# A change to a kernel

A Trainium2 kernel in raw Bass for eight cores. Each change is traced through the code before it is run; then its result is given, and at the end why.

## The inputs

The reference program's inputs, by name, type and shape, before any split over the cores:

~~~text
x: float32 [8, 128, 256]
ctx_2048: float32 [8, 128, 256]
mask_1xSxS2_ff0: float32 [1, 128, 128]
L0_xattn_Wq: float32 [256, 2048]
L0_xattn_bq: float32 [2048]
L0_xattn_Wk: float32 [256, 512]
L0_xattn_bk: float32 [512]
L0_xattn_Wv: float32 [256, 512]
L0_xattn_bv: float32 [512]
L0_xattn_Wo: float32 [2048, 256]
L0_xattn_qn_w: float32 [128]
L0_xattn_kn_w: float32 [128]
L0_ffn_gate_weight: float32 [32, 256]
L0_ffn_gate_up_proj: float32 [32, 192, 256]
L0_ffn_down_proj: float32 [32, 256, 96]
L1_xattn_wq: float32 [256, 256]
L1_xattn_bq: float32 [256]
L1_xattn_wkv: float32 [512, 256]
L1_xattn_bkv: float32 [512]
L1_xattn_wp: float32 [256, 256]
L1_xattn_bp: float32 [256]
L1_ffn_gate_w: float32 [1024, 256]
L1_ffn_gate_b: float32 [1024]
L1_ffn_val_w: float32 [1024, 256]
L1_ffn_val_b: float32 [1024]
L1_ffn_out_w: float32 [256, 1024]
L1_ffn_out_b: float32 [256]
~~~

## The kernel

This version passes the check below. Parts that the changes do not touch are left out, as marked.

~~~python
from contextlib import ExitStack
import concourse.bass as bass
from concourse import mybir
P = 128
BANK = 512
F32 = mybir.dt.float32
F32R = mybir.dt.float32r
BF16 = mybir.dt.bfloat16
ALU = mybir.AluOpType
ACT = mybir.ActivationFunctionType
AX_X = mybir.AxisListType.X
CORES = 8
B, S, D = 8, 128, 256
KC = D // P
NH0, NKV0, HD0 = 16, 4, 128
GH = NH0 // NKV0
NE, TOPK, INTER = 32, 8, 96
THRESHOLD = 0.8
EG = 4
NG = NE // EG
GW = EG * INTER
GT = GW // P
NH1 = 16
HD1 = D // NH1
HC = P // HD1
HB = 4
VW = HD1 + 1
LAST1 = D - HB * HD1
HIDDEN = 4 * D
HALF = HIDDEN // 2
QUARTER = HIDDEN // 4
POOLS = 208
QUADRANT = 32
HT = HIDDEN // P
RND = 12582912.0
LN_EPS, RMS_EPS = 1e-5, 1e-6
WGU = 2 * KC * GW
WDN = GT * D
WM = WGU + WDN
LEAD = 4
SPLIT_DOWN = (1, 3, 4, 5, 6)
WHOLE_DOWN = tuple(g for g in range(NG) if g not in SPLIT_DOWN)
POOL_DOWN = 5
VECTOR_DOWN = tuple(g for g in SPLIT_DOWN if g != POOL_DOWN)
WARM_START, WARM_NORM, WARM_PROBS, WARM_LAST, WARM_OUT, WARM_HIDDEN = 9, 15, 2, 1, 6, 15
BQ0, BV0, QN, KN, BQ1, BK1 = (slice(a, a + n) for a, n in ((0, NH0), (16, NKV0), (20, 1), (21, 1), (22, KC), (24, KC)))
COLS = 26
BV1, BP, BG, BVAL, BO = (slice(a, a + n) for a, n in (
    (0, D), (D, D), (2 * D, HIDDEN), (2 * D + HIDDEN, HIDDEN), (2 * D + 2 * HIDDEN, D)))
ROWS = 3 * D + 2 * HIDDEN
K_MADE, K_BIASED, K_SQ, K_SUMS, K_NORM, K_SCALED, K_TURNED, K_KEPT = range(1, 9)
SIGNALS = """
x_in ctx_in cols_in mask_in bk_in wk_in wv_in gate_in wkv1_in wqp_in bias1_in wf_in0 wf_in1 wf_in2 out_stored
ident ones head_mask powers key_scale
vpe1 rstd1 xn1 x1_turned x1_kept vpe2 rstd2 xn2 x2_turned x2_kept vpe3 rstd3 vpe4 rstd4
keys0 v_made v_kept
q_made q_kept q_sq ssq q_eps q_norm scores scores_read maxima exps sums_inverted probs p_turned p_kept pv o_kept y0 x1_added
logits r_max ex comb x_hi x_lo wgu_hi wgu_lo0 wgu_lo1 wdn_hi wdn_lo wdn_lo_pool
gate_up silu gu weighed h_turned h_hi h_split h_kept down
k1_made k1_kept v1_made v1_kept v1_ready keys1
wqp_scale wqp_ready wqp_turned wqp_kept wp_split units_zeroed
wsum gamma_made gamma_ready wf_raw wf_clipped wf_ready
x3_scale x3_ready x3_turned x3_kept q1_made q1_hi q1_kept k1_split s1 s1_max s1_exp p1_turned p1_kept0 p1_kept1
pv1 o1_made o1_by_127 o_ready o_turned o1_kept out1 x2_biased x3_added
x4_ready x4_turned x4_kept mm_gate mm_val gate_b_split val_biased gate_silu
# ... lines 66 to 68 left out
def build(nc, io, out):
    with ExitStack() as ctx:
        room = ctx
        def sb(name, shape, dt=F32):
            return room.enter_context(nc.sbuf_tensor(name, shape, dt))
        psum = ctx.enter_context(nc.psum_tensor("psum", [P, 8 * BANK], F32))
        bank = [psum[:, i * BANK:(i + 1) * BANK] for i in range(8)]
        s = {n: ctx.enter_context(nc.semaphore(n)) for n in SIGNALS}
        wq_in = [ctx.enter_context(nc.semaphore(f"wq_in{g}")) for g in range(NKV0)]
        wo_in = [ctx.enter_context(nc.semaphore(f"wo_in{g}")) for g in range(NKV0)]
        wm_in = [ctx.enter_context(nc.semaphore(f"wm_in{g}")) for g in range(NG)]
# ... lines 80 to 86 left out
        wm = sb("wm", [P, NG, WM])
# ... lines 88 to 135 left out
        r_max = sb("r_max", [P, 1])
# ... lines 137 to 141 left out
        tinv = sb("tinv", [P, 2])
# ... lines 143 to 147 left out
        comb = sb("comb", [P, NE])
# ... lines 149 to 155 left out
        low = sb("low", [P, 4])
# ... lines 157 to 165 left out
        inv_unit = sb("inv_unit", [P, 1])
        unit_hi = sb("unit_hi", [P, 1], F32R)
        v1b = sb("v1b", [P, NH1, VW])
        attention1 = ctx.enter_context(ExitStack())
        room = attention1
        silu = sb("silu", [P, 2, GW])
        gu = sb("gu", [P, 3, GW])
        h0 = sb("h0", [P, 2, GW])
        h0_t = sb("h0_t", [P, 2, GW])
        rest = sb("rest", [P, NE + TOPK])
        sel = sb("sel", [P, NE])
        r_prob = sb("r_prob", [P, NE + TOPK])
        x_dq = sb("x_dq", [P, D])
        x3_t = sb("x3_t", [P, KC, S])
# ... lines 180 to 195 left out
        wgh = sb("wgh", [P, 2, WGU], F32R)
        wgl = sb("wgl", [P, 2, WGU], F32R)
# ... lines 198 to 210 left out
        units = sb("units", [P, 3 * QUADRANT])
# ... lines 212 to 220 left out
        SA, SB, TURN, QA, QB, PT, OT, ACC = 0, 7, 2, 4, 5, 6, 3, 1
        q_bank = (bank[QA], bank[QB])
        s_bank = (bank[SA], bank[SB])
        gu_bank = ((bank[3], bank[4]), (bank[5], bank[6]), (bank[7], bank[0]))
# ... lines 225 to 227 left out
        H_BANK = (0, 4, 5, 3)
        turned_quarter = lambda i: by_head(bank[H_BANK[i]][:, 0:QUARTER], QUARTER // P)
        turned_place = lambda i: hid_t[:, i * HT // 4:(i + 1) * HT // 4, :]
        LATE = 6
        def s1_parts(j):
            halves = ((s1_bank[0], 0, HB // 2), (bank[ACC], HB // 2, HB))
            return [(to[:, 0:(end - first) * S], first, end) for to, first, end in (halves if j == 0 else ((s1_bank[j], 0, HB),))]
        block = ctx.enter_context(nc.Block())
        def wait_kept(engine, g):
            if g in SPLIT_DOWN:
                engine.wait_ge(s["h_split"], SPLIT_DOWN.index(g) + 1)
            else:
                engine.wait_ge(s["h_kept"], WHOLE_DOWN.index(g) + 1)
        def turned_bank(g):
            return bank[0] if g >= LEAD and g % 2 == 0 else bank[TURN]
        def down_place(g):
            if g < LEAD:
                return wdh[:, :], wdl[:, :]
            i, half = divmod(g - LEAD, 2)
            at = slice(half * WDN, (half + 1) * WDN)
            return wgh[:, i, at], wgl[:, i, at]
        by_head = lambda a, n: a.rearrange("p (h e) -> p h e", h=n)
        spread = lambda a, n: a.rearrange("p (h o) -> p h o", o=1).broadcast_to([P, a.shape[1], n])
# ... lines 251 to 277 left out
        def _(pe):
            def turn(to, src, n, signal):
                for c in range(n):
                    last = nc.tensor.transpose(to[:, c * P:(c + 1) * P], src[:, c * P:(c + 1) * P], ident[:, :])
                last.then_inc(s[signal], 1)
            def keep_clock(n, to):
                for _ in range(n):
                    nc.tensor.matmul(to[:, 0:P], ones[:, :], ones[:, :], start=True, stop=True)
# ... lines 286 to 295 left out
            def queries(g):
                if g == 0:
                    pe.wait_ge(s["x1_kept"], 1)
                pe.wait_ge(wq_in[g], 16)
                if g >= 2:
                    pe.wait_ge(s["q_kept"], g - 1)
                for r in range(GH):
                    for c in range(KC):
                        last = nc.tensor.matmul(q_bank[g % 2][:, r * S:(r + 1) * S], wq[:, g, c, r * HD0:(r + 1) * HD0],
                                                xn_t[:, 0, c, :], start=c == 0, stop=c == KC - 1)
                last.then_inc(s["q_made"], 1)
            def values():
                pe.wait_ge(s["wv_in"], 16)
                for c in range(KC):
                    last = nc.tensor.matmul(bank[ACC], ctx_t[:, c, :], wkv0[:, 1, c, :], start=c == 0, stop=c == KC - 1)
                last.then_inc(s["v_made"], 1)
            def turn_keys():
                pe.wait_ge(s["keys0"], K_SCALED)
                turn(bank[PT], k_scaled, NKV0, "keys0")
            def sums_of_squares(g):
                pe.wait_ge(s["q_sq"], g + 1)
                if g >= 1:
                    pe.wait_ge(s["q_eps"], g)
                for r in range(GH):
                    h = g * GH + r
                    last = nc.tensor.matmul(bank[TURN][:, D + h:D + h + 1], q_sq[:, g % 2, r * S:(r + 1) * S], ones[:, 0:1],
                                            start=True, stop=True)
                last.then_inc(s["ssq"], 1)
            def scores(g):
                pe.wait_ge(s["q_kept"], g + 1)
                if g == 0:
                    pe.wait_ge(s["keys0"], K_KEPT)
                if g >= 2:
                    pe.wait_ge(s["scores_read"], g - 1)
                for r in range(GH):
                    last = nc.tensor.matmul(s_bank[g % 2][:, r * S:(r + 1) * S], q_t[:, g, r * S:(r + 1) * S],
                                            k_t[:, g * HD0:(g + 1) * HD0], start=True, stop=True)
                last.then_inc(s["scores"], 1)
            def turn_probs(g):
                pe.wait_ge(s["probs"], g + 1)
                if g >= 1:
                    pe.wait_ge(s["p_kept"], g)
                turn(bank[PT], probn[:, g % 2], GH, "p_turned")
            def attend(g):
                pe.wait_ge(s["p_kept"], g + 1)
                if g == 0:
                    pe.wait_ge(s["v_kept"], 1)
                if g >= 1:
                    pe.wait_ge(s["o_kept"], g)
                nc.tensor.matmul(bank[OT], v[:, g * HD0:(g + 1) * HD0], p_t[:, g % 2], start=True, stop=True).then_inc(s["pv"], 1)
            def out_projection(g, first, end):
                pe.wait_ge(s["o_kept"], g + 1)
                pe.wait_ge(wo_in[g], 16)
                for r in range(first, end):
                    h = g * GH + r
                    last = nc.tensor.matmul(bank[ACC][:, 0:D], o_t[:, g % 2, r * S:(r + 1) * S], wo[:, h, :],
                                            start=h == 0, stop=h == NH0 - 1)
                if end == GH:
                    last.then_inc(s["y0"], 1)
            def keys1():
                pe.wait_ge(s["wkv1_in"], 16)
                pe.wait_ge(s["q_kept"], NKV0)
                for j in range(KC):
                    for c in range(KC):
                        last = nc.tensor.matmul(bank[QA][:, j * S:(j + 1) * S], wkv1[:, c, j * P:(j + 1) * P], ctx_t[:, c, :],
                                                start=c == 0, stop=c == KC - 1)
                last.then_inc(s["k1_made"], 1)
            def values1():
                for c in range(KC):
                    last = nc.tensor.matmul(bank[QB][:, 0:D], ctx_t[:, c, :], wkv1[:, c, D:2 * D], start=c == 0, stop=c == KC - 1)
                last.then_inc(s["v1_made"], 1)
# ... lines 367 to 395 left out
            def weight_sizes():
                pe.wait_ge(s["wsum"], 3)
                pe.wait_ge(s["scores_read"], NKV0)
                nc.tensor.matmul(bank[SB][:, 0:3], ones[:, :], wsum[:, :], start=True, stop=True).then_inc(s["gamma_made"], 1)
# ... lines 400 to 415 left out
            for c in range(KC):
                last = nc.tensor.matmul(bank[TURN][:, D:D + NE], xn_t[:, 1, c, :], gate_t[:, c, :], start=c == 0, stop=c == KC - 1)
            last.then_inc(s["logits"], 1)
            def gate_up(g):
                pe.wait_ge(wm_in[g], 16)
                if g == 0:
                    pe.wait_ge(s["o_kept"], NKV0)
                    pe.wait_ge(s["k1_kept"], 1)
                if g == 1:
                    pe.wait_ge(s["v1_kept"], 1)
                    pe.wait_ge(s["wqp_kept"], 2)
                if g == 2:
                    pe.wait_ge(s["gamma_ready"], 1)
                if g >= 3:
                    pe.wait_ge(s["gu"], g - 2)
                if g >= LEAD:
                    pe.wait_ge(s["x_lo"], 1)
                    pe.wait_ge(s["wgu_lo0"], g - LEAD + 1)
                    pe.wait_ge(s["wgu_lo1"], g - LEAD + 1)
                    for half in range(2):
                        for c in range(KC):
                            at = slice((half * KC + c) * GW, (half * KC + c + 1) * GW)
                            high, low = wgh[:, g % 2, at], wgl[:, g % 2, at]
                            to = gu_bank[g % 3][half][:, 0:GW]
                            nc.tensor.matmul(to, xh[:, c, :], high, start=c == 0, stop=False)
                            nc.tensor.matmul(to, xh[:, c, :], low, start=False, stop=False)
                            last = nc.tensor.matmul(to, xl[:, c, :], high, start=False, stop=c == KC - 1)
                    last.then_inc(s["gate_up"], 1)
                    return
                for half in range(2):
                    for c in range(KC):
                        at = (half * KC + c) * GW
                        last = nc.tensor.matmul(gu_bank[g % 3][half][:, 0:GW], xn_t[:, 1, c, :], wm[:, g, at:at + GW],
                                                start=c == 0, stop=c == KC - 1)
                last.then_inc(s["gate_up"], 1)
            def turn_hidden(g):
                pe.wait_ge(s["weighed"], g + 1)
                if g == 0:
                    pe.wait_ge(s["r_max"], 1)
                    pe.wait_ge(s["ex"], 1)
                if 1 <= g < LEAD:
                    wait_kept(pe, g - 1)
                if g > LEAD:
                    wait_kept(pe, g - 2)
                turn(turned_bank(g), h0[:, g % 2], GT, "h_turned")
            def down(g):
                wait_kept(pe, g)
                to = bank[ACC][:, 0:D]
                if g not in SPLIT_DOWN:
                    for t in range(GT):
                        at = WGU + t * D
                        last = nc.tensor.matmul(to, h0_t[:, g % 2, t * P:(t + 1) * P], wm[:, g, at:at + D],
                                                start=False, stop=g == NG - 1 and t == GT - 1)
                else:
                    if g == POOL_DOWN:
                        pe.wait_ge(s["wdn_lo_pool"], 1)
                    else:
                        pe.wait_ge(s["wdn_lo"], VECTOR_DOWN.index(g) + 1)
                    place = down_place(g)
                    for t in range(GT):
                        high, low = (w[:, t * D:(t + 1) * D] for w in place)
                        h_high, h_low = (h[:, g % 2, t * P:(t + 1) * P] for h in (hh, hl))
                        nc.tensor.matmul(to, h_high, high, start=False, stop=False)
                        nc.tensor.matmul(to, h_high, low, start=False, stop=False)
                        last = nc.tensor.matmul(to, h_low, high, start=False, stop=g == NG - 1 and t == GT - 1)
                last.then_inc(s["down"], 1)
            for g in range(LEAD):
                gate_up(g)
            for g in range(LEAD):
                turn_hidden(g)
                if g == LEAD - 1:
                    pe.wait_ge(s["gu"], LEAD + 2)
                    turn_hidden(LEAD)
                gate_up(g + LEAD)
                down(g)
            for g in range(LEAD, NG):
                if g + 1 < NG:
                    turn_hidden(g + 1)
# ... lines 494 to 519 left out
            def turn_probs1(j):
                pe.wait_ge(s["s1_exp"], j + 1)
                if j >= 2:
                    pe.wait_ge(s[f"p1_kept{j % 2}"], j // 2)
                for r in range(HB):
                    last = nc.tensor.transpose(p1_bank[j % 2][:, r * S:(r + 1) * S], prob1[:, j * HB + r, :], ident[:, :])
                last.then_inc(s["p1_turned"], 1)
            def attend1(j):
                pe.wait_ge(s[f"p1_kept{j % 2}"], j // 2 + 1)
                if j == 0:
                    pe.wait_ge(s["v1_ready"], 1)
                for r in range(HB):
                    h = j * HB + r
                    to = bank[ACC][:, h * VW:(h + 1) * VW] if j < 3 else bank[LATE][:, r * VW:(r + 1) * VW]
                    last = nc.tensor.matmul(to, p1_t[:, j, r * S:(r + 1) * S],
                                            v1b[:, h, :], start=True, stop=True)
                last.then_inc(s["pv1"], 1)
# ... lines 537 to 590 left out
        def _(dve):
            steps = [0]
            def chained(ins):
                steps[0] += 1
                ins.then_inc(s["chain"], 1)
                dve.wait_ge(s["chain"], steps[0])
            def moments(n, src):
                i = n - 1
                chained(nc.vector.bn_stats(stats[:, i, :], src))
                chained(nc.vector.bn_aggr(mv[:, i, :], stats[:, i, :]))
            def variance(n):
                i = n - 1
                nc.vector.tensor_scalar(vpe[:, i:i + 1], mv[:, i, 1:2], LN_EPS, None, ALU.add).then_inc(s[f"vpe{n}"], 1)
            def normed(n, src):
                i = n - 1
                dve.wait_ge(s[f"rstd{n}"], 1)
                return nc.vector.tensor_scalar(xn[:, :], src[:, :], mv[:, i, 0:1], rstd[:, i:i + 1], ALU.subtract, ALU.mult)
# ... lines 608 to 631 left out
            def bias_keys():
                dve.wait_ge(s["bk_in"], 16)
                dve.wait_ge(s["keys0"], K_MADE)
                nc.vector.tensor_tensor(k[:, :], bank[SA], k[:, :], ALU.add).then_inc(s["keys0"], 1)
            def key_sums():
                dve.wait_ge(s["keys0"], K_SQ)
                chained(nc.vector.tensor_reduce(k_sum[:, 0, :], by_head(k_sq[:, :], NKV0), AX_X, ALU.add))
                nc.vector.tensor_scalar(k_sum[:, 1, :], k_sum[:, 0, :], HD0 * RMS_EPS, None, ALU.add).then_inc(s["keys0"], 1)
            def scale_keys():
                dve.wait_ge(s["keys0"], K_NORM)
                nc.vector.tensor_tensor(by_head(k_scaled[:, :], NKV0), by_head(k[:, :], NKV0), spread(k_norm[:, :], HD0),
                                        ALU.mult).then_inc(s["keys0"], 1)
            def keep_queries(g):
                dve.wait_ge(s["q_made"], g + 1)
                nc.vector.tensor_tensor(by_head(q_t[:, g, :], GH), by_head(q_bank[g % 2], GH),
                                        spread(cols[:, g * GH:(g + 1) * GH], S), ALU.add).then_inc(s["q_kept"], 1)
            def query_sums(g):
                dve.wait_ge(s["ssq"], g + 1)
                nc.vector.tensor_scalar(q_eps[:, heads(g)], bank[TURN][:, D + g * GH:D + (g + 1) * GH], HD0 * RMS_EPS, None,
                                        ALU.add).then_inc(s["q_eps"], 1)
            def masked_scores(g):
                dve.wait_ge(s["scores"], g + 1)
                dve.wait_ge(s["q_norm"], g + 1)
                if g == 0:
                    dve.wait_ge(s["mask_in"], 16)
                if g >= 2:
                    dve.wait_ge(s["exps"], g - 1)
                for r in range(GH):
                    h = g * GH + r
                    last = nc.vector.scalar_tensor_tensor(sc[:, g % 2, r * S:(r + 1) * S], s_bank[g % 2][:, r * S:(r + 1) * S],
                                                          q_norm[:, h:h + 1], mask[:, :], ALU.mult, ALU.add)
                last.then_inc(s["scores_read"], 1)
            def largest_scores(g):
                dve.wait_ge(s["scores_read"], g + 1)
                nc.vector.tensor_reduce(nmax[:, heads(g)], by_head(sc[:, g % 2], GH), AX_X, ALU.max, negate=True
                                        ).then_inc(s["maxima"], 1)
            def invert_sums(g):
                dve.wait_ge(s["exps"], g + 1)
                nc.vector.reciprocal(rinv[:, heads(g)], rsum[:, heads(g)]).then_inc(s["sums_inverted"], 1)
            def scales_of_wqp():
                dve.wait_ge(s["wqp_in"], 16)
                for j in range(2):
                    last = nc.vector.tensor_reduce(w_amax[:, j * KC:(j + 1) * KC], wqp[:, j * KC:(j + 1) * KC, :], AX_X, ALU.max,
                                                   apply_absolute_value=True)
                chained(last)
                chained(nc.vector.tensor_scalar(w_scale[:, :], w_amax[:, :], 1.0 / 127.0, 1e-8, ALU.mult, ALU.max))
                nc.vector.reciprocal(w_inv[:, :], w_scale[:, :]).then_inc(s["wqp_scale"], 1)
            def dequantised_wqp():
                dve.wait_ge(s["wqp_scale"], 1)
                for r in range(2 * KC):
                    last = nc.vector.tensor_scalar(wqp[:, r, :], wqp[:, r, :], w_inv[:, r:r + 1], RND, ALU.mult, ALU.add)
                chained(last)
                for r in range(2 * KC):
                    last = nc.vector.tensor_scalar(wqp[:, r, :], wqp[:, r, :], RND, w_scale[:, r:r + 1], ALU.subtract, ALU.mult)
                last.then_inc(s["wqp_ready"], 1)
            def keep_out(g):
                dve.wait_ge(s["pv"], g + 1)
                if g >= 2:
                    dve.wait_ge(s["y0"], g - 1)
                nc.vector.tensor_scalar(o_t[:, g % 2], bank[OT], cols[:, BV0][:, g:g + 1], None, ALU.add).then_inc(s["o_kept"], 1)
# ... lines 692 to 723 left out
            chained(nc.vector.bn_aggr(mv[:, 1, :], stats[:, 1, :]))
            nc.vector.tensor_scalar(xn[:, :], x1[:, :], mv[:, 1, 0:1], None, ALU.subtract).then_inc(s["xn2"], 1)
            nc.vector.tensor_scalar(vpe[:, 1:2], mv[:, 1, 1:2], LN_EPS, None, ALU.add).then_inc(s["vpe2"], 1)
            def gammas():
                dve.wait_ge(s["gamma_made"], 1)
                chained(nc.vector.tensor_scalar(gamma[:, :], bank[SB][:, 0:3], 1.0 / (D * HIDDEN), 1e-5, ALU.mult, ALU.max))
                nc.vector.reciprocal(ginv[:, :], gamma[:, :]).then_inc(s["gamma_ready"], 1)
            def low_x():
                dve.wait_ge(s["x_hi"], 1)
                nc.vector.tensor_tensor(xl[:, :, :], xn_t[:, 1], xh[:, :, :].bitcast(F32), ALU.subtract).then_inc(s["x_lo"], 1)
            gammas()
            nc.vector.memset(r_prob[:, NE:], -1.0)
            dve.wait_ge(s["logits"], 1)
            dve.wait_ge(s["rstd2"], 1)
            chained(nc.vector.tensor_reduce(r_max[:, :], bank[TURN][:, D:D + NE], AX_X, ALU.max, negate=True))
            nc.vector.tensor_tensor(r_max[:, :], r_max[:, :], rstd[:, 1:2], ALU.mult).then_inc(s["r_max"], 1)
            dve.wait_ge(s["ex"], 1)
            chained(nc.vector.reciprocal(r_inv[:, :], r_sum[:, :]))
            chained(nc.vector.tensor_scalar(r_prob[:, 0:NE], r_ex[:, :], r_inv[:, 0:1], None, ALU.mult))
# ... lines 743 to 753 left out
            chained(nc.vector.tensor_reduce(tsum[:, 1:2], kept[:, :], AX_X, ALU.add))
            chained(nc.vector.tensor_scalar(tsum[:, 1:2], tsum[:, 1:2], 1e-12, None, ALU.max))
            chained(nc.vector.reciprocal(tinv[:, 1:2], tsum[:, 1:2]))
            nc.vector.tensor_tensor(tinv[:, 1:2], tinv[:, 1:2], rstd[:, 1:2], ALU.mult)
            chained(nc.vector.match_replace(rest[:, :], find[:, :], r_prob[:, :], -2.0))
            chained(nc.vector.tensor_tensor(sel[:, :], rest[:, 0:NE], r_prob[:, 0:NE], ALU.not_equal))
            nc.vector.scalar_tensor_tensor(comb[:, :], sel[:, :], tinv[:, 1:2], r_prob[:, 0:NE], ALU.mult, ALU.mult
                                           ).then_inc(s["comb"], 1)
            def gate_times_up(g):
                dve.wait_ge(s["silu"], g + 1)
                if g >= 3:
                    dve.wait_ge(s["weighed"], g - 2)
                nc.vector.tensor_tensor(gu[:, g % 3, :], silu[:, g % 2, :], gu_bank[g % 3][1][:, 0:GW], ALU.mult).then_inc(s["gu"], 1)
            def clipped_wf(j):
                dve.wait_ge(s["wf_raw"], j + 1)
                nc.vector.tensor_scalar(wf[:, j, :], wf[:, j, :], RND + 1.0, RND - 1.0, ALU.min, ALU.max).then_inc(s["wf_clipped"], 1)
            def ternary_wf(j):
                dve.wait_ge(s["wf_clipped"], j + 1)
                nc.vector.tensor_scalar(w_ffn[:, j, :], wf[:, j, :], RND, None, ALU.subtract).then_inc(s["wf_ready"], 1)
            def low_gate_up(g):
                dve.wait_ge(s["wgu_hi"], 2 * (g - LEAD) + 2)
                at = slice(WGU // 2, WGU)
                nc.vector.tensor_tensor(wgl[:, g % 2, at], wm[:, g, at], wgh[:, g % 2, at].bitcast(F32), ALU.subtract
                                        ).then_inc(s["wgu_lo1"], 1)
            def low_down(g):
                dve.wait_ge(s["wdn_hi"], SPLIT_DOWN.index(g) + 1)
                high, low = down_place(g)
                nc.vector.tensor_tensor(low, wm[:, g, WGU:], high.bitcast(F32), ALU.subtract).then_inc(s["wdn_lo"], 1)
            def low_hidden(g):
                dve.wait_ge(s["h_hi"], SPLIT_DOWN.index(g) + 1)
                nc.vector.tensor_tensor(hl[:, g % 2, :], turned_bank(g)[:, 0:GW], hh[:, g % 2, :].bitcast(F32), ALU.subtract
                                        ).then_inc(s["h_split"], 1)
            gate_times_up(0)
            low_x()
            clipped_wf(0)
            gate_times_up(1)
            ternary_wf(0)
            low_gate_up(LEAD)
            gate_times_up(2)
            low_gate_up(LEAD + 1)
            gate_times_up(3)
            low_down(1)
            gate_times_up(4)
            low_hidden(1)
            low_gate_up(LEAD + 2)
            clipped_wf(1)
            gate_times_up(5)
            low_gate_up(LEAD + 3)
            gate_times_up(6)
            low_down(3)
            low_hidden(3)
            low_hidden(4)
            low_down(4)
            dve.wait_ge(s["k1_split"], 1)
            nc.vector.tensor_tensor(k1_lo[:, :, :], k1_t[:, :, :], k1_hi[:, :, :].bitcast(F32), ALU.subtract).then_inc(s["k1_split"], 1)
            gate_times_up(7)
            low_hidden(5)
            low_down(6)
            low_hidden(6)
            ternary_wf(1)
            dve.wait_ge(s["down"], NG)
            x2 = bank[ACC][:, 0:D]
            chained(normed_and_quantised(3, x2, 0, 1e-8))
            dve.wait_ge(s["x3_scale"], 1)
            nc.vector.tensor_scalar(x_dq[:, :], whole[:, :], RND, scale[:, 0:1], ALU.subtract, ALU.mult).then_inc(s["x3_ready"], 1)
            nc.vector.tensor_tensor(x2b[:, :], x2, bias1[:, BP], ALU.add).then_inc(s["x2_biased"], 1)
            clipped_wf(2)
            for c in range(KC):
                dve.wait_ge(s["q1_hi"], c + 1)
                nc.vector.scalar_tensor_tensor(q1_lo[:, c, :], q1_bank[c][:, 0:S], cols[:, BQ1][:, c:c + 1], q1_hi[:, c, :].bitcast(F32),
                                               ALU.add, ALU.subtract).then_inc(s["q1_kept"], 1)
            def largest1(j):
                for i, (part, first, end) in enumerate(s1_parts(j)):
                    dve.wait_ge(s["s1"], j + 2 if j else i + 1)
                    nc.vector.tensor_reduce(nmax1[:, j * HB + first:j * HB + end], by_head(part, end - first), AX_X, ALU.max,
                                            negate=True).then_inc(s["s1_max"], 1)
            def keep_probs1(j):
                dve.wait_ge(s["p1_turned"], j + 1)
                nc.vector.tensor_copy(p1_t[:, j, :], p1_bank[j % 2]).then_inc(s[f"p1_kept{j % 2}"], 1)
            def weighted_values(h, n, sums):
                part = sums[:, 0:n * VW].rearrange("p (h d) -> p h d", h=n)
                chained(nc.vector.reciprocal(rinv1[:, h:h + n], part[:, :, HD1]))
                nc.vector.tensor_tensor(by_head(o1[:, h * HD1:(h + n) * HD1], n), part[:, :, 0:HD1], spread(rinv1[:, h:h + n], HD1),
                                        ALU.mult).then_inc(s["o1_made"], 1)
# ... lines 838 to 881 left out
            def hidden(half):
                dve.wait_ge(s["gate_silu"], half + 1)
                dve.wait_ge(s["val_biased"], half + 1)
                at = slice(half * HALF + POOLS, (half + 1) * HALF)
                nc.vector.tensor_tensor(hid[:, at], gate_s[:, at], val[:, at], ALU.mult).then_inc(s["hid_dve"], 1)
# ... lines 887 to 909 left out
        def _(act):
# ... lines 911 to 913 left out
            def keep_x(n):
                act.wait_ge(s[f"x{n}_turned"], 1)
                nc.scalar.activation(xn_t[:, n - 1], by_head(bank[TURN][:, 0:D], KC), ACT.Copy).then_inc(s[f"x{n}_kept"], 1)
            def keep_keys():
                act.wait_ge(s["keys0"], K_TURNED)
                act.wait_ge(s["key_scale"], 1)
                nc.scalar.activation(k_t[:, :], bank[PT], ACT.Copy, scale=key_scale[:, 0:1]).then_inc(s["keys0"], 1)
            def squares(g):
                act.wait_ge(s["q_kept"], g + 1)
                if g >= 2:
                    act.wait_ge(s["ssq"], g - 1)
                nc.scalar.activation(q_sq[:, g % 2], q_t[:, g], ACT.Square).then_inc(s["q_sq"], 1)
            def exps(g):
                act.wait_ge(s["maxima"], g + 1)
                if g >= 2:
                    act.wait_ge(s["probs"], g - 1)
                for r in range(GH):
                    h = g * GH + r
                    last = nc.scalar.activation(prob[:, g % 2, r * S:(r + 1) * S], sc[:, g % 2, r * S:(r + 1) * S], ACT.Exp,
                                                bias=nmax[:, h:h + 1], accum_out=rsum[:, h:h + 1])
                last.then_inc(s["exps"], 1)
            def keep_probs(g):
                act.wait_ge(s["p_turned"], g + 1)
                if g >= 2:
                    act.wait_ge(s["pv"], g - 1)
                nc.scalar.activation(p_t[:, g % 2], bank[PT], ACT.Copy).then_inc(s["p_kept"], 1)
            def keep_out(g):
                act.wait_ge(s["pv"], g + 1)
                if g >= 2:
                    act.wait_ge(s["y0"], g - 1)
                nc.scalar.activation(o_t[:, g % 2], bank[OT], ACT.Identity, bias=cols[:, BV0][:, g:g + 1]).then_inc(s["o_kept"], 1)
# ... lines 945 to 964 left out
            def sizes(j):
                act.wait_ge(s[f"wf_in{j}"], 16)
                act.wait_ge(s["q_made"], NKV0)
                if j == 2:
                    act.wait_ge(s["wsum"], 1)
                own = wq[:, j % 2 * KC:(j % 2 + 1) * KC]
                nc.scalar.activation(own, wf[:, j, :].rearrange("p (g c n) -> p g c n", g=KC, c=KC), ACT.Abs,
                                     accum_out=wsum[:, j:j + 1]).then_inc(s["wsum"], 1)
# ... lines 973 to 981 left out
            act.wait_ge(s["x2_kept"], 1)
            nc.scalar.activation(xh[:, :, :], xn_t[:, 1], ACT.Copy).then_inc(s["x_hi"], 1)
            for j in range(2):
                act.wait_ge(s["wqp_turned"], j + 1)
                nc.scalar.activation(wqp_t[:, j], by_head(bank[(SA, PT)[j]], KC), ACT.Copy).then_inc(s["wqp_kept"], 1)
            act.wait_ge(s["r_max"], 1)
            nc.scalar.activation(r_ex[:, :], bank[TURN][:, D:D + NE], ACT.Exp, bias=r_max[:, 0:1], scale=rstd[:, 1:2], accum_out=r_sum[:, 0:1]
                                 ).then_inc(s["ex"], 1)
            def silus(g):
                act.wait_ge(s["gate_up"], g + 1)
                if g >= 2:
                    act.wait_ge(s["gu"], g - 1)
                nc.scalar.activation(silu[:, g % 2, :], gu_bank[g % 3][0][:, 0:GW], ACT.Silu, scale=rstd[:, 1:2]).then_inc(s["silu"], 1)
            def keep_hidden(g):
                act.wait_ge(s["h_turned"], g + 1)
                if g >= 2:
                    act.wait_ge(s["down"], g - 1)
                if g not in SPLIT_DOWN:
                    nc.scalar.activation(h0_t[:, g % 2, :], turned_bank(g)[:, 0:GW], ACT.Copy).then_inc(s["h_kept"], 1)
                else:
                    nc.scalar.activation(hh[:, g % 2, :], turned_bank(g)[:, 0:GW], ACT.Copy).then_inc(s["h_hi"], 1)
            def high_gate_up(g, half):
                act.wait_ge(wm_in[g], 16)
                if g >= LEAD + 2:
                    act.wait_ge(s["gate_up"], g - 1)
                at = slice(half * WGU // 2, (half + 1) * WGU // 2)
                nc.scalar.activation(wgh[:, g % 2, at], wm[:, g, at], ACT.Copy).then_inc(s["wgu_hi"], 1)
            def high_down(g):
                act.wait_ge(wm_in[g], 16)
                if g == SPLIT_DOWN[1]:
                    act.wait_ge(s["down"], SPLIT_DOWN[0] + 1)
                if g >= LEAD:
                    act.wait_ge(s["gate_up"], LEAD + 3 + (g - LEAD) // 2)
                nc.scalar.activation(down_place(g)[0], wm[:, g, WGU:], ACT.Copy).then_inc(s["wdn_hi"], 1)
            def raw_wf(j):
                act.wait_ge(s["gamma_ready"], 1)
                nc.scalar.activation(wf[:, j, :], wf[:, j, :], ACT.Copy, bias=RND, scale=ginv[:, j:j + 1]).then_inc(s["wf_raw"], 1)
# ... lines 1019 to 1051 left out
            nc.scalar.activation(seen[:, 0:1], ident[:, 0:1], ACT.Exp)
            act.wait_ge(s["down"], NG)
            act.wait_ge(s["bias1_in"], 16)
            nc.scalar.activation(gate_b[:, :], bias1[0:3 * QUADRANT, BG], ACT.Copy).then_inc(s["gate_b_split"], 1)
            nc.scalar.activation(wp_hi[:, :, :], wqp_t[:, 1], ACT.Copy).then_inc(s["wp_split"], 1)
            act.wait_ge(s["x3_turned"], 1)
            nc.scalar.activation(x3_t[:, :, :], by_head(bank[TURN][:, 0:D], KC), ACT.Copy).then_inc(s["x3_kept"], 1)
            for c in range(KC):
                act.wait_ge(s["q1_made"], c + 1)
                nc.scalar.activation(q1_hi[:, c, :], q1_bank[c][:, 0:S], ACT.Identity, bias=cols[:, BQ1][:, c:c + 1]).then_inc(s["q1_hi"], 1)
            def exps1(j):
                for i, (part, first, end) in enumerate(s1_parts(j)):
                    act.wait_ge(s["s1_max"], j + 2 if j else i + 1)
                    for r in range(end - first):
                        h = j * HB + first + r
                        last = nc.scalar.activation(prob1[:, h, :], part[:, r * S:(r + 1) * S], ACT.Exp, bias=nmax1[:, h:h + 1])
                last.then_inc(s["s1_exp"], 1)
# ... lines 1069 to 1075 left out
            act.wait_ge(s["o_turned"], 1)
            nc.scalar.activation(o1_t[:, :, :], by_head(bank[TURN][:, 0:D], KC), ACT.Copy, bias=-RND).then_inc(s["o1_kept"], 1)
            nc.scalar.activation(seen[:, 1:2], ident[:, 0:1], ACT.Silu)
            act.wait_ge(s["x4_turned"], 1)
            nc.scalar.activation(x4_t[:, :, :], by_head(bank[TURN][:, 0:D], KC), ACT.Copy, bias=-RND).then_inc(s["x4_kept"], 1)
            act.wait_ge(s["x4_turned"], 2)
            nc.scalar.activation(units_t[:, :], bank[TURN][0:3 * QUADRANT, 0:P], ACT.Copy).then_inc(s["x4_kept"], 1)
# ... lines 1083 to 1099 left out
        def _(pool):
            nc.gpsimd.memset(ident[:, :], 0.0).then_inc(s["ident"], 1)
            nc.gpsimd.memset(pos_half[:, :], 0.5).then_inc(s["powers"], 1)
            nc.gpsimd.memset(neg_half[:, :], -0.5).then_inc(s["powers"], 1)
            pool.wait_ge(s["ident"], 1)
            nc.gpsimd.affine_select(out=ident[:, :], in_=ident[:, :], compare_op=ALU.not_equal, fill=1.0,
                                    base=0, pattern=[[-1, P]], channel_multiplier=1).then_inc(s["ident"], 1)
            def inverse_std(n, count=1):
                i = n - 1
                pool.wait_ge(s[f"vpe{n}"], count)
                nc.gpsimd.tensor_tensor(rstd[:, i:i + 1], vpe[:, i:i + 1], neg_half[:, 0:1], ALU.pow).then_inc(s[f"rstd{n}"], 1)
            pool.wait_ge(s["powers"], 2)
            inverse_std(1)
            nc.gpsimd.memset(head_mask[:, :], float(HD1) ** -0.5).then_inc(s["head_mask"], 1)
            pool.wait_ge(s["head_mask"], 1)
            nc.gpsimd.affine_select(out=head_mask[:, :], in_=head_mask[:, :], compare_op=ALU.is_ge, fill=0.0,
                                    base=0, pattern=[[-HD1, HC]], channel_multiplier=1).then_inc(s["head_mask"], 1)
            pool.wait_ge(s["head_mask"], 2)
            nc.gpsimd.affine_select(out=head_mask[:, :], in_=head_mask[:, :], compare_op=ALU.is_ge, fill=0.0,
                                    base=HD1 - 1, pattern=[[HD1, HC]], channel_multiplier=-1).then_inc(s["head_mask"], 1)
            def query_norms(g):
                pool.wait_ge(s["q_eps"], g + 1)
                nc.gpsimd.tensor_tensor(q_norm[:, heads(g)], q_eps[:, heads(g)], neg_half[:, :], ALU.pow).then_inc(s["q_norm"], 1)
            def normed_probs(g):
                pool.wait_ge(s["sums_inverted"], g + 1)
                if g >= 2:
                    pool.wait_ge(s["p_turned"], g - 1)
                nc.gpsimd.tensor_tensor(by_head(probn[:, g % 2], GH), by_head(prob[:, g % 2], GH), spread(rinv[:, heads(g)], S),
                                        ALU.mult).then_inc(s["probs"], 1)
            pool.wait_ge(s["keys0"], K_SUMS)
            nc.gpsimd.tensor_tensor(k_norm[:, :], k_sum[:, 1, :], neg_half[:, :], ALU.pow).then_inc(s["keys0"], 1)
            query_norms(0)
            query_norms(1)
# ... lines 1133 to 1136 left out
            normed_probs(2)
            normed_probs(3)
            inverse_std(2)
            def spread_keys(to, parts, c):
                keys = parts[:, c, :].rearrange("p (o e) -> p o e", o=1).broadcast_to([P, HC, S])
                nc.gpsimd.tensor_tensor(to[:, c], keys, spread(head_mask[:, :], S), ALU.mult).then_inc(s["keys1"], 1)
            def weigh(g):
                pool.wait_ge(s["gu"], g + 1)
                if g == 0:
                    pool.wait_ge(s["comb"], 1)
                if g >= 2:
                    pool.wait_ge(s["h_turned"], g - 1)
                nc.gpsimd.tensor_tensor(by_head(h0[:, g % 2, :], EG), by_head(gu[:, g % 3, :], EG),
                                        spread(comb[:, g * EG:(g + 1) * EG], INTER), ALU.mult).then_inc(s["weighed"], 1)
            def low_gate_up(g):
                pool.wait_ge(s["wgu_hi"], 2 * (g - LEAD) + 1)
                at = slice(0, WGU // 2)
                nc.gpsimd.tensor_tensor(wgl[:, g % 2, at], wm[:, g, at], wgh[:, g % 2, at].bitcast(F32), ALU.subtract
                                        ).then_inc(s["wgu_lo0"], 1)
            def low_down(g):
                pool.wait_ge(s["wdn_hi"], SPLIT_DOWN.index(g) + 1)
                high, low = down_place(g)
                nc.gpsimd.tensor_tensor(low, wm[:, g, WGU:], high.bitcast(F32), ALU.subtract).then_inc(s["wdn_lo_pool"], 1)
            weigh(0)
            nc.gpsimd.memset(v1b[:, :, HD1:VW], 1.0)
            weigh(1)
            low_gate_up(LEAD)
            low_gate_up(LEAD + 1)
            weigh(2)
            low_gate_up(LEAD + 2)
            weigh(3)
            weigh(4)
            low_gate_up(LEAD + 3)
            weigh(5)
            weigh(6)
            low_down(POOL_DOWN)
            weigh(7)
            nc.gpsimd.memset(units[:, :], 0.0).then_inc(s["units_zeroed"], 1)
            pool.wait_ge(s["down"], LEAD)
            pool.wait_ge(s["head_mask"], 3)
            pool.wait_ge(s["k1_split"], 1)
            for c in range(KC):
                spread_keys(kd_hi, k1_hi[:, :, :].bitcast(F32), c)
            pool.wait_ge(s["bias1_in"], 16)
            pool.wait_ge(s["v1_kept"], 1)
            nc.gpsimd.tensor_tensor(v1b[:, :, 0:HD1], by_head(v1[:, :], NH1), by_head(bias1[:, BV1], NH1), ALU.add).then_inc(s["v1_ready"], 1)
            def floor_and_inverse_std(n, i):
                pool.wait_ge(s[f"vpe{n}"], 1)
                nc.gpsimd.tensor_tensor(low[:, i:i + 1], low[:, i:i + 1], pos_half[:, :], ALU.pow).then_inc(s[f"rstd{n}"], 1)
                inverse_std(n, 2)
            floor_and_inverse_std(3, 0)
            pool.wait_ge(s["k1_split"], 2)
            pool.wait_ge(s["down"], NG)
            for c in range(KC):
                spread_keys(kd_lo, k1_lo, c)
            pool.wait_ge(s["wp_split"], 1)
            nc.gpsimd.tensor_tensor(wp_lo[:, :, :], wqp_t[:, 1], wp_hi[:, :, :].bitcast(F32), ALU.subtract).then_inc(s["wp_split"], 1)
            pool.wait_ge(s["wp_split"], 2)
            pool.wait_ge(s["gate_b_split"], 1)
            low_row = gate_b[QUADRANT:QUADRANT + 1, :]
            nc.gpsimd.tensor_tensor(low_row, bias1[QUADRANT:QUADRANT + 1, BG], low_row.bitcast(F32), ALU.subtract
                                    ).then_inc(s["gate_b_split"], 1)
            pool.wait_ge(s["gate_b_split"], 2)
            floor_and_inverse_std(4, 2)
            nc.gpsimd.tensor_tensor(x3b[:, :], x3[:, :], bias1[:, BO], ALU.add).then_inc(s["x3_biased"], 1)
            for half in range(2):
                pool.wait_ge(s["gate_silu"], half + 1)
                pool.wait_ge(s["val_biased"], half + 1)
                at = slice(half * HALF, half * HALF + POOLS)
                nc.gpsimd.tensor_tensor(hid[:, at], gate_s[:, at], val[:, at], ALU.mult).then_inc(s["hid_pool"], 1)
def lay_out(i):
    import numpy as np
    a = {n: np.asarray(w) for n, w in i.items()}
    def chunked(w):
        return w.reshape(-1, P, w.shape[1]).transpose(1, 0, 2)
# ... lines 1212 to 1216 left out
    gu = a["L0_ffn_gate_up_proj"]
    inner = [w.reshape(NG, GW, KC, P).transpose(0, 3, 2, 1).reshape(NG, P, KC * GW) for w in (gu[:, :INTER], gu[:, INTER:])]
    down = a["L0_ffn_down_proj"].transpose(0, 2, 1).reshape(NG, GT, P, D).transpose(0, 2, 1, 3).reshape(NG, P, GT * D)
# ... lines 1220 to 1232 left out
def kernel(**inputs):
    import numpy as np
    import concourse.bacc as bacc
    from concourse.bass_utils import run_bass_kernel_spmd
    nc = bacc.Bacc("TRN2", target_bir_lowering=False, num_devices=CORES)
    maps = lay_out(inputs)
    io = {n[3:]: nc.dram_tensor(n, w.shape, mybir.dt.from_np(w.dtype), kind="ExternalInput").ap() for n, w in maps[0].items()}
    out = nc.dram_tensor("out", (S, D), F32, kind="ExternalOutput").ap()
    build(nc, io, out)
    r = run_bass_kernel_spmd(nc, maps, core_ids=list(range(CORES)))
    return np.stack([r.results[b]["out"] for b in range(CORES)])
~~~

## The check

Each version is built for the chip and then run in the instruction-level simulator with its race detector on. The run must end, and the outputs must be finite and agree with the reference within bounds. A version can fail by a data race, a semaphore race, a deadlock, NaN or inf, wrong values, a read of memory that it has not written, or a refusal by the build. The simulator fills memory that was never written with NaN and refuses most reads of bytes that still belong to an earlier tile. The race detector takes semaphore waits and drains, with what follows from them, as order. Queue order serves between TensorE's matmuls and transposes, except in the row-tile case below; on another engine it does not order a compute instruction's write after an earlier compute instruction's read, whatever the distance. It also counts as data races, when nothing orders them, two engines on one PSUM bank and 32-partition quadrant, reads included; two matmuls from different row tiles of one tiling mode into one bank and quadrant; and two Pool instructions in which different Q7 cores both read or both write the same 16 partitions, the cores being counted from each operand's start partition. A wait on an engine's compute instruction covers its earlier compute instructions. Most reads of SBUF or PSUM bytes last written under another tensor's name are refused, padding included.

## Change 1, to the kernel above

~~~diff
--- before.py
+++ after.py
@@ -40,8 +40,6 @@
 LEAD = 4
 SPLIT_DOWN = (1, 3, 4, 5, 6)
 WHOLE_DOWN = tuple(g for g in range(NG) if g not in SPLIT_DOWN)
-POOL_DOWN = 5
-VECTOR_DOWN = tuple(g for g in SPLIT_DOWN if g != POOL_DOWN)
 WARM_START, WARM_NORM, WARM_PROBS, WARM_LAST, WARM_OUT, WARM_HIDDEN = 9, 15, 2, 1, 6, 15
 BQ0, BV0, QN, KN, BQ1, BK1 = (slice(a, a + n) for a, n in ((0, NH0), (16, NKV0), (20, 1), (21, 1), (22, KC), (24, KC)))
 COLS = 26
@@ -55,8 +53,8 @@
 vpe1 rstd1 xn1 x1_turned x1_kept vpe2 rstd2 xn2 x2_turned x2_kept vpe3 rstd3 vpe4 rstd4
 keys0 v_made v_kept
 q_made q_kept q_sq ssq q_eps q_norm scores scores_read maxima exps sums_inverted probs p_turned p_kept pv o_kept y0 x1_added
-logits r_max ex comb x_hi x_lo wgu_hi wgu_lo0 wgu_lo1 wdn_hi wdn_lo wdn_lo_pool
-gate_up silu gu weighed h_turned h_hi h_split h_kept down
+logits r_max ex x_hi x_lo wgu_hi wgu_lo wdn_hi wdn_lo
+gate_up silu weighed h_turned h_hi h_split h_kept down
 k1_made k1_kept v1_made v1_kept v1_ready keys1
 wqp_scale wqp_ready wqp_turned wqp_kept wp_split units_zeroed
 wsum gamma_made gamma_ready wf_raw wf_clipped wf_ready
@@ -169,8 +167,7 @@
         attention1 = ctx.enter_context(ExitStack())
         room = attention1
         silu = sb("silu", [P, 2, GW])
-        gu = sb("gu", [P, 3, GW])
-        h0 = sb("h0", [P, 2, GW])
+        h0 = sb("h0", [P, 3, GW])
         h0_t = sb("h0_t", [P, 2, GW])
         rest = sb("rest", [P, NE + TOPK])
         sel = sb("sel", [P, NE])
@@ -427,12 +424,11 @@
                 if g == 2:
                     pe.wait_ge(s["gamma_ready"], 1)
                 if g >= 3:
-                    pe.wait_ge(s["gu"], g - 2)
+                    pe.wait_ge(s["weighed"], g - 2)
                 if g >= LEAD:
                     pe.wait_ge(s["x_lo"], 1)
-                    pe.wait_ge(s["wgu_lo0"], g - LEAD + 1)
-                    pe.wait_ge(s["wgu_lo1"], g - LEAD + 1)
                     for half in range(2):
+                        pe.wait_ge(s["wgu_lo"], 2 * (g - LEAD) + half + 1)
                         for c in range(KC):
                             at = slice((half * KC + c) * GW, (half * KC + c + 1) * GW)
                             high, low = wgh[:, g % 2, at], wgl[:, g % 2, at]
@@ -457,7 +453,7 @@
                     wait_kept(pe, g - 1)
                 if g > LEAD:
                     wait_kept(pe, g - 2)
-                turn(turned_bank(g), h0[:, g % 2], GT, "h_turned")
+                turn(turned_bank(g), h0[:, g % 3], GT, "h_turned")
             def down(g):
                 wait_kept(pe, g)
                 to = bank[ACC][:, 0:D]
@@ -467,10 +463,7 @@
                         last = nc.tensor.matmul(to, h0_t[:, g % 2, t * P:(t + 1) * P], wm[:, g, at:at + D],
                                                 start=False, stop=g == NG - 1 and t == GT - 1)
                 else:
-                    if g == POOL_DOWN:
-                        pe.wait_ge(s["wdn_lo_pool"], 1)
-                    else:
-                        pe.wait_ge(s["wdn_lo"], VECTOR_DOWN.index(g) + 1)
+                    pe.wait_ge(s["wdn_lo"], SPLIT_DOWN.index(g) + 1)
                     place = down_place(g)
                     for t in range(GT):
                         high, low = (w[:, t * D:(t + 1) * D] for w in place)
@@ -484,7 +477,7 @@
             for g in range(LEAD):
                 turn_hidden(g)
                 if g == LEAD - 1:
-                    pe.wait_ge(s["gu"], LEAD + 2)
+                    pe.wait_ge(s["weighed"], LEAD + 2)
                     turn_hidden(LEAD)
                 gate_up(g + LEAD)
                 down(g)
@@ -757,13 +750,16 @@
             nc.vector.tensor_tensor(tinv[:, 1:2], tinv[:, 1:2], rstd[:, 1:2], ALU.mult)
             chained(nc.vector.match_replace(rest[:, :], find[:, :], r_prob[:, :], -2.0))
             chained(nc.vector.tensor_tensor(sel[:, :], rest[:, 0:NE], r_prob[:, 0:NE], ALU.not_equal))
-            nc.vector.scalar_tensor_tensor(comb[:, :], sel[:, :], tinv[:, 1:2], r_prob[:, 0:NE], ALU.mult, ALU.mult
-                                           ).then_inc(s["comb"], 1)
-            def gate_times_up(g):
+            chained(nc.vector.scalar_tensor_tensor(comb[:, :], sel[:, :], tinv[:, 1:2], r_prob[:, 0:NE], ALU.mult, ALU.mult))
+            def weighed_gate_times_up(g):
                 dve.wait_ge(s["silu"], g + 1)
                 if g >= 3:
-                    dve.wait_ge(s["weighed"], g - 2)
-                nc.vector.tensor_tensor(gu[:, g % 3, :], silu[:, g % 2, :], gu_bank[g % 3][1][:, 0:GW], ALU.mult).then_inc(s["gu"], 1)
+                    dve.wait_ge(s["h_turned"], g - 2)
+                for e in range(EG):
+                    at = slice(e * INTER, (e + 1) * INTER)
+                    last = nc.vector.scalar_tensor_tensor(h0[:, g % 3, at], gu_bank[g % 3][1][:, at], comb[:, g * EG + e:g * EG + e + 1],
+                                                          silu[:, g % 2, at], ALU.mult, ALU.mult)
+                last.then_inc(s["weighed"], 1)
             def clipped_wf(j):
                 dve.wait_ge(s["wf_raw"], j + 1)
                 nc.vector.tensor_scalar(wf[:, j, :], wf[:, j, :], RND + 1.0, RND - 1.0, ALU.min, ALU.max).then_inc(s["wf_clipped"], 1)
@@ -771,10 +767,11 @@
                 dve.wait_ge(s["wf_clipped"], j + 1)
                 nc.vector.tensor_scalar(w_ffn[:, j, :], wf[:, j, :], RND, None, ALU.subtract).then_inc(s["wf_ready"], 1)
             def low_gate_up(g):
-                dve.wait_ge(s["wgu_hi"], 2 * (g - LEAD) + 2)
-                at = slice(WGU // 2, WGU)
-                nc.vector.tensor_tensor(wgl[:, g % 2, at], wm[:, g, at], wgh[:, g % 2, at].bitcast(F32), ALU.subtract
-                                        ).then_inc(s["wgu_lo1"], 1)
+                for half in range(2):
+                    dve.wait_ge(s["wgu_hi"], 2 * (g - LEAD) + half + 1)
+                    at = slice(half * WGU // 2, (half + 1) * WGU // 2)
+                    nc.vector.tensor_tensor(wgl[:, g % 2, at], wm[:, g, at], wgh[:, g % 2, at].bitcast(F32), ALU.subtract
+                                            ).then_inc(s["wgu_lo"], 1)
             def low_down(g):
                 dve.wait_ge(s["wdn_hi"], SPLIT_DOWN.index(g) + 1)
                 high, low = down_place(g)
@@ -783,30 +780,31 @@
                 dve.wait_ge(s["h_hi"], SPLIT_DOWN.index(g) + 1)
                 nc.vector.tensor_tensor(hl[:, g % 2, :], turned_bank(g)[:, 0:GW], hh[:, g % 2, :].bitcast(F32), ALU.subtract
                                         ).then_inc(s["h_split"], 1)
-            gate_times_up(0)
+            weighed_gate_times_up(0)
             low_x()
             clipped_wf(0)
-            gate_times_up(1)
+            weighed_gate_times_up(1)
             ternary_wf(0)
+            weighed_gate_times_up(2)
             low_gate_up(LEAD)
-            gate_times_up(2)
+            weighed_gate_times_up(3)
             low_gate_up(LEAD + 1)
-            gate_times_up(3)
             low_down(1)
-            gate_times_up(4)
             low_hidden(1)
+            weighed_gate_times_up(4)
             low_gate_up(LEAD + 2)
             clipped_wf(1)
-            gate_times_up(5)
+            weighed_gate_times_up(5)
             low_gate_up(LEAD + 3)
-            gate_times_up(6)
             low_down(3)
             low_hidden(3)
+            weighed_gate_times_up(6)
             low_hidden(4)
             low_down(4)
+            low_down(5)
             dve.wait_ge(s["k1_split"], 1)
             nc.vector.tensor_tensor(k1_lo[:, :, :], k1_t[:, :, :], k1_hi[:, :, :].bitcast(F32), ALU.subtract).then_inc(s["k1_split"], 1)
-            gate_times_up(7)
+            weighed_gate_times_up(7)
             low_hidden(5)
             low_down(6)
             low_hidden(6)
@@ -990,7 +988,7 @@
             def silus(g):
                 act.wait_ge(s["gate_up"], g + 1)
                 if g >= 2:
-                    act.wait_ge(s["gu"], g - 1)
+                    act.wait_ge(s["weighed"], g - 1)
                 nc.scalar.activation(silu[:, g % 2, :], gu_bank[g % 3][0][:, 0:GW], ACT.Silu, scale=rstd[:, 1:2]).then_inc(s["silu"], 1)
             def keep_hidden(g):
                 act.wait_ge(s["h_turned"], g + 1)
@@ -1140,37 +1138,9 @@
             def spread_keys(to, parts, c):
                 keys = parts[:, c, :].rearrange("p (o e) -> p o e", o=1).broadcast_to([P, HC, S])
                 nc.gpsimd.tensor_tensor(to[:, c], keys, spread(head_mask[:, :], S), ALU.mult).then_inc(s["keys1"], 1)
-            def weigh(g):
-                pool.wait_ge(s["gu"], g + 1)
-                if g == 0:
-                    pool.wait_ge(s["comb"], 1)
-                if g >= 2:
-                    pool.wait_ge(s["h_turned"], g - 1)
-                nc.gpsimd.tensor_tensor(by_head(h0[:, g % 2, :], EG), by_head(gu[:, g % 3, :], EG),
-                                        spread(comb[:, g * EG:(g + 1) * EG], INTER), ALU.mult).then_inc(s["weighed"], 1)
-            def low_gate_up(g):
-                pool.wait_ge(s["wgu_hi"], 2 * (g - LEAD) + 1)
-                at = slice(0, WGU // 2)
-                nc.gpsimd.tensor_tensor(wgl[:, g % 2, at], wm[:, g, at], wgh[:, g % 2, at].bitcast(F32), ALU.subtract
-                                        ).then_inc(s["wgu_lo0"], 1)
-            def low_down(g):
-                pool.wait_ge(s["wdn_hi"], SPLIT_DOWN.index(g) + 1)
-                high, low = down_place(g)
-                nc.gpsimd.tensor_tensor(low, wm[:, g, WGU:], high.bitcast(F32), ALU.subtract).then_inc(s["wdn_lo_pool"], 1)
-            weigh(0)
+            pool.wait_ge(s["gate_up"], 1)
             nc.gpsimd.memset(v1b[:, :, HD1:VW], 1.0)
-            weigh(1)
-            low_gate_up(LEAD)
-            low_gate_up(LEAD + 1)
-            weigh(2)
-            low_gate_up(LEAD + 2)
-            weigh(3)
-            weigh(4)
-            low_gate_up(LEAD + 3)
-            weigh(5)
-            weigh(6)
-            low_down(POOL_DOWN)
-            weigh(7)
+            pool.wait_ge(s["weighed"], NG)
             nc.gpsimd.memset(units[:, :], 0.0).then_inc(s["units_zeroed"], 1)
             pool.wait_ge(s["down"], LEAD)
             pool.wait_ge(s["head_mask"], 3)
~~~

### Trace

1. Hunks in order.
 - POOL_DOWN and VECTOR_DOWN go.
 - Signals `comb`, `gu`, `wdn_lo_pool`, `wgu_lo0` and `wgu_lo1` go; `wgu_lo` is new.
 - Buffer `gu` [P,3,384] goes; `h0` grows from 2 to 3 slots.
 - PE `gate_up`: bank reuse waits on `weighed`; one `wgu_lo` wait per half.
 - `turn_hidden` reads `h0[:, g % 3]`; `down` waits on `wdn_lo` by SPLIT_DOWN index; the wait before `turn_hidden(LEAD)` is now `weighed` >= 6.
 - Vector: `comb` is chained; `weighed_gate_times_up` (WG below) uses four scalar_tensor_tensor; `low_gate_up` does both halves; the call order changes and `low_down(5)` is added.
 - ACT: `silus` waits on `weighed`.
 - Pool: `weigh`, `low_gate_up` and `low_down` go; waits `gate_up` >= 1 and `weighed` >= NG are added around two memsets.

2. New instruction. WG reads `gu_bank[g % 3][1][:, at]` (PSUM), the scalar `comb[:, g*EG+e : +1]` (SBUF, f32) and `silu[:, g % 2, at]` (SBUF), and writes SBUF. There is one PSUM tensor input, which the Trainium skill's PSUM page allows for VectorE. All operands start at partition 0. For g=0, e=3: columns 288:384, comb column 3. For g=7, e=3: comb column 31 of 32. The product up·comb·silu matches the old formula apart from rounding. This operand set is legal and in bounds.

3. Is `comb` complete before the first WG? Its writer is now `chained(...)`, so Vector waits on `chain` for that instruction. The removed `comb` wait belonged to Pool, which no longer reads it.

4. `h0` slots. WG(g>=3) waits `h_turned` >= g-2. g=3: h_turned>=1, so turn 0 has read slot 0. g=5: >=3, turn 2 has read slot 2. g=7: >=5, turn 4 has read slot 1. PE turns 0..7 in order, so the counts name those turns. The reader waits `weighed` >= g+1, set by the fourth piece, and that covers the first three.

5. `silu` slots. silus(2) waits weighed>=1; silus(7) waits >=6, so WG(5) has read slot 1. Each is two groups back, as two slots require.

6. PSUM banks. gate_up(3) waits weighed>=1: WG(0) has read bank 4, and it had waited for `silu` 1, so ACT is off bank 3. gate_up(7) waits >=5, freeing banks 5 and 6 from group 4. turn_hidden(4) writes bank 0, which is gu_bank[2][1] of groups 2 and 5; `weighed` >= 6 means WG(5) has read it. turn_hidden(6) also writes bank 0, behind wait_kept(4). No two engines meet in one bank.

7. `wgu_lo`. low_gate_up(4) raises it to 1 and 2; gate_up(4) waits 1 then 2. g=7: waits 7 and 8, raised by the fourth call. Only Vector increments. Overwriting wgl slot 0 for g=6: Vector waits `wgu_hi` >= 5, and ACT raised that after `gate_up` >= 5, so gate_up(4) has finished. The second half waits 6. Clean.

8. `wdn_lo`. Vector calls low_down in order 1, 3, 4, 5, 6, giving 1..5; PE waits 1, 2, 3, 4, 5. low_down(5) writes wgl[:,0,768:1536]. It waits wdn_hi>=4; ACT's high_down(5) waited gate_up>=7, so gate_up(6), the last gate reader of slot 0, is complete. low_down(6) goes to slot 1 behind gate_up>=8.

9. Deadlock, early trips. Vector: WG0, low_x, clip 0, WG1, ternary 0, WG2, lgu4, WG3, lgu5, ld1, lh1, WG4. PE: gate_up 0..3 (the last needs weighed 1), turn 0, gate_up(4) (weighed 2, wgu_lo 2), down 0, turn 1, gate_up(5) (weighed 3, wgu_lo 4), down 1. WG3 needs turn 0 and gate_up(3), both ahead of any need for lgu4. lh1 needs keep_hidden(1), from turn 1, which stands behind gate_up(4), for which lgu4 is done. Does anything before keep_hidden(1) need WG4? silus(5) asks weighed>=4, that is WG3; high_gate_up(7) asks gate_up>=6, that is gate_up(5), needing weighed 3. No cycle here.

10. Later trips. Vector: lgu6, clip 1, WG5, lgu7, ld3, lh3, WG6, lh4, ld4, ld5, k1 split, WG7, lh5, ld6, lh6. WG5 needs silu 6 and turn 2, which PE does after down(1) (lh1 done). PE: turn 2, gate_up(6), down 2, turn 3, weighed>=6, turn 4, gate_up(7), down 3. lh3 needs keep_hidden(3): turn 3 and down>=2. If ACT has silus(7) ahead of it, that needs gate_up(7) (weighed 5, wgu_lo 8) and weighed 6, all before lh3. WG6 is first needed by turn 6. turn 6 comes after down(4), needing lh4 and ld4, both ahead of ld5. WG7 needs turn 4. Could ld5 block on high_down(5) placed behind something needing WG7? Only keep_hidden(7) needs turn 7; the old Pool order had low_down(5) before weigh(7), so a running kernel already had high_down(5) earlier.

11. The ACT call order (lines 1019 to 1051) is left out. A dependence that remains on it: WG2 now precedes lgu4. That would stall only if something ahead of silus(2) on ACT needed gate_up(4). silus(2) itself needs only gate_up(2) and weighed 1. The printed lines place nothing of that kind there.

12. Pool removal. The waits that leave are gu, comb, h_turned up to 6, wgu_hi and wdn_hi. Is the `v1b` memset still ordered after whatever its bytes held? Pool has waited `vpe2`, covering Vector through that point, and now `gate_up` >= 1; gate_up(0) follows o_kept 4, k1_kept, the logits and the earlier PE work. Only Vector's router work is no longer covered, and its buffers are live under their own names. The exact address under `v1b` depends on left-out lines.

13. `units` memset: `weighed` >= 8 covers Vector through WG7, and with it h_turned>=5; the old chain had 6. Then `down` >= 4 guards kd_hi. h0 and units are both in the attention1 room, and nothing printed makes them share bytes. On Pool, neighbouring memsets start at partition 0, so the cores keep their own partitions.

14. Space and placement: gu frees 4608 B per partition, h0 adds 1536 B, so 3072 B less. `rest`, `sel` and `r_prob` move down by that amount and are written early, after gamma_made (which follows wsum 3 and scores_read 4) and after x1 has been formed on Vector. The older bytes below belong to attention-0 tensors whose printed readers are finished by then; the full map is left out. The first read of every moved buffer still follows its own write.

15. Weighing. Counts, slots, banks and both queue orders close on printed lines. The riskiest new access is WG's write of `h0[:, g % 3]` while PE turns earlier groups; `dve.wait_ge(s["h_turned"], g - 2)` closes it. The remaining risk is the shifted layout and the unseen ACT order. The forecast is a pass.

Verdict before the run: it passes the check (chance of passing: 80 in 100).

### Result

The version passed the check. It also gave the right result on a Trainium2 chip.

## Why change 1 passed

A near version failed with a data race:

~~~text
RaceCondition: Single-core race (core 0)
WRITE(units) without proper synchronization with prior op READ(silu) which is DVE instruction #128, but this WRITE is only synchronized with DVE instructions through #127.
Prior Instruction I-905 : DVE TensorScalarPtr wait:S[h_turned]>=4 out=[dt.float32@h0_set:[[1152, 128], [1, 96]]] in=[dt.float32@psum_set+2048:[[4096, 128], [1, 96]], dt.float32@comb_set+24:[[32, 128], [1, 1]], dt.float32@silu_set:[[768, 128], [1, 96]]] op0=AluOpType.mult reverse0=False op1=AluOpType.mult reverse1=False apply_transpose=False is_tensor_scalar_addr=False is_scalar_tensor_tensor=True is_tensor_tensor_scan=False negate_second_output=False 
[cut]
~~~

From that version to this one:

~~~diff
--- before.py
+++ after.py
@@ -1141,5 +1141,5 @@
             pool.wait_ge(s["gate_up"], 1)
             nc.gpsimd.memset(v1b[:, :, HD1:VW], 1.0)
-            pool.wait_ge(s["down"], LEAD)
+            pool.wait_ge(s["weighed"], NG)
             nc.gpsimd.memset(units[:, :], 0.0).then_inc(s["units_zeroed"], 1)
             pool.wait_ge(s["down"], LEAD)
~~~

The version holds because every count that moved still names the right group. The place easiest to break is Pool's clearing of `units`. The message shows that `units` occupies bytes that `silu` occupied.

The read it names is the first piece of group 6: `h_turned` >= 4 is g - 2, `comb` is at element 24, PSUM element 2048 is bank 4, and `silu` is at slot 0. That read covers 96 floats, or 384 bytes, the size of `units` per partition.

The near version waited with `pool.wait_ge(s["down"], LEAD)`. `down(3)` waits for `h_split` of group 3, so it covers Vector through `low_hidden(3)`. The next Vector instruction is that first piece of group 6, which matches "#127" against "#128".

In this version `pool.wait_ge(s["weighed"], NG)` waits for Vector's last weighing, so all reads of `silu` are over. Each of those reads had waited for `silu`, so ACT's writes are covered too. In the passing kernel before the change, `weigh(7)` protected the memset by waiting for `gu` >= 8.

The deciding rule comes from the check and the message: a write needs semaphore order after another engine's read of the same bytes, even under another tensor's name.

The trace in hindsight. The forecast was right. Step 13 decided the delicate place: `weighed` >= 8 covers Vector through group 7. Its address doubt, "nothing printed makes them share bytes", concerned `h0`; the message shows the overlap is with `silu`. Its statement that "h0 and units are both in the attention1 room" is false: `silu` and `h0` are entered in that room together, and a tensor held in the room beside `silu` could not share its bytes, so `units` is placed after the room has given them up. An overlap with the first 384 bytes of `silu` ends before byte 768, short of a tensor declared after its 3072 bytes.

Step 12 is false in "Only Vector's router work is no longer covered": `weigh(0)` waited for `gu` >= 1, which also covered ACT's `ex` and `silus(0)`. `gate_up` >= 1 covers neither. The pass settles that this did no harm in the simulator.

Steps 9 to 11 rested partly on ACT's left-out order, and steps 12 and 14 on the left-out layout. The pass settles these doubts for the check.

To carry over. When work leaves an engine, check each memset that stays there against the last readers of the bytes it reuses, under their old names too, and find which instruction on the reading engine the new wait really covers.
